# A change to a kernel

A Trainium2 kernel in raw Bass. Each change is traced through the code before it is run; then its result is given, and at the end why.

## The inputs

The reference program's inputs, by name, type and shape:

~~~text
x: float32 [4, 512, 256]
ctx_1024: float32 [4, 512, 256]
g_xattn: float32 [1]
g_ffn: float32 [1]
L0_xattn_Wq: float32 [256, 256]
L0_xattn_bq: float32 [256]
L0_xattn_Wk: float32 [256, 256]
L0_xattn_bk: float32 [256]
L0_xattn_Wv: float32 [256, 256]
L0_xattn_bv: float32 [256]
L0_xattn_Wo: float32 [256, 256]
L0_xattn_bo: float32 [256]
L0_ffn_w_router: float32 [256, 8]
L0_ffn_fc1_w: float32 [8, 256, 512]
L0_ffn_fc2_w: float32 [8, 256, 256]
L0_ffn_gate_w: float32 [256, 512]
L0_ffn_up_w: float32 [256, 512]
L0_ffn_down_w: float32 [512, 256]
~~~

## The kernel

This version passes the check below. Parts that the changes do not touch are left out, as marked.

~~~python
from contextlib import ExitStack
import concourse.bass as bass
from concourse import mybir
P = 128
ALU = mybir.AluOpType
ACT = mybir.ActivationFunctionType
AX = mybir.AxisListType
F32 = mybir.dt.float32
BF16 = mybir.dt.bfloat16
U32 = mybir.dt.uint32
I32 = mybir.dt.int32
def flamingo_layer(nc, x, ctxT, g_xattn, g_ffn, WqT, bq, WkT, bk, WvT, bv, WoT, bo,
                   w_router, fc1_w, fc2_w, gate_w, up_w, down_w, out):
    B, S, D = x.shape
    H = 16
    DK = D // H
# ... lines 17 to 19 left out
    DC = D // P
# ... lines 21 to 25 left out
    G = 4
    NG = H // G
    GROUPS = B * NG
    TERMS = 6
    Q_PART = [0, 1, 2, 0, 1, 0]
    K_PART = [0, 0, 0, 1, 1, 2]
    KS = TERMS * DK
    KM = KS + 2
    VW = 2 * DK
    VS = DK + 1
    VROW = (H - 1) * VS + VW
    SLOTS = (2 * T + E * (P - 1)) // P
    UN = 3
    assert SLOTS % UN == 0
    PASSES = SLOTS // UN
    EPS = 1e-5
    q_scr = nc.dram_tensor("q_parts", (B, 3, D, S), BF16, kind="Internal").ap()
    k_scr = nc.dram_tensor("k_parts", (B, 3, D, S), BF16, kind="Internal").ap()
    CAP = T + P
    SPARE = SLOTS - 2 * T // P
    ROWS = E * CAP + SPARE * P
    DT = D + 2
    slot_x = nc.dram_tensor("slot_x", (ROWS, DT), F32, kind="Internal").ap()
    token_y = nc.dram_tensor("token_y", (2 * T + SLOTS * P, D), F32, kind="Internal").ap()
    with ExitStack() as stack:
        def sb(name, shape, dt=F32):
            return stack.enter_context(nc.sbuf_tensor(name, shape, dt))
        def sem(name):
            return stack.enter_context(nc.semaphore(name))
        def sems(name, n):
# ... lines 56 to 62 stand in the diff
        wgate = sb("wgate", [P, DC, ISH])
        wup = sb("wup", [P, DC, ISH])
        wdown = sb("wdown", [P, IC, D])
        fc2 = sb("fc2", [P, IE // P, E, D])
        bias_qk = sb("bias_qk", [P, 2, DC])
        bias_sc = sb("bias_sc", [P, 2, DC])
        bv_row = sb("bv_row", [P, D])
        bo_row = sb("bo_row", [P, D])
        tg_bo = sb("tg_bo", [P, D])
        gates = sb("gates", [P, 2])
        tg = sb("tg", [P, 2])
        X = sb("X", [P, NT, D])
        CH = sb("CH", [P, NT, DT])
        ZERO = sb("ZERO", [P, DT])
        stats = sb("stats", [P, NT, 6])
        mv = sb("mv", [P, NT, 2])
        var_eps = sb("var_eps", [P, NT])
        rstd = sb("rstd", [P, NT])
        minus_half = sb("minus_half", [P, NT])
        R1 = sb("R1", [P, 8192])
        R2 = sb("R2", [P, 8192])
        R3 = sb("R3", [P, 8192])
        R4 = sb("R4", [P, NT * VROW + 1024])
        PS = stack.enter_context(nc.psum_tensor("PS", [P, 8, 512], F32))
        fc1 = R3[:, :].rearrange("p (c e n) -> p c e n", c=DC, e=E)
# ... lines 88 to 93 stand in the diff
               for g in range(NG)]
        PT = R2[:, :].rearrange("p (k h n) -> p k h n", k=TB, h=G)
        VA = R4[:, 0:NT * VROW].rearrange("p (t w) -> p t w", t=NT)
        OT = [R4[:, NT * VROW + 512 * i:NT * VROW + 512 * (i + 1)] for i in range(2)]
        nmax = sb("nmax", [P, 2, G * TB])
        mparts = sb("mparts", [G * TB, 2, 2, P], BF16)
        rden = sb("rden", [P, 2, TB, G])
        CTT = R4[:, 0:2048].rearrange("p (s c n) -> p s c n", s=2, c=DC)
        H2T = R1[:, 0:4096].rearrange("p (c n) -> p c n", c=DC)
        SG = R2[:, 4096:5120].rearrange("p (s n) -> p s n", s=2)
        HS = R1[:, 4096:8192].rearrange("p (s c n) -> p s c n", s=2, c=IC)
        XG = R4[:, 3072:3072 + UN * DT].rearrange("p (s d) -> p s d", s=UN)
        XGT = R4[:, 768:1536].rearrange("p (s d) -> p s d", s=UN)
        HE = R4[:, 1536:2304].rearrange("p (s d) -> p s d", s=UN)
        HET = R4[:, 2304:3072].rearrange("p (s d) -> p s d", s=UN)
        SE = R2[:, 5120:5888].rearrange("p (s d) -> p s d", s=UN)
        YE = R2[:, 5888:6656].rearrange("p (s d) -> p s d", s=UN)
        GA = R3[:, :].rearrange("p (t k d) -> p t k d", t=NT, k=2)
        LG = sb("LG", [P, NT, E])
        mx8 = sb("mx8", [P, NT, 8])
# ... lines 114 to 126 left out
        spill = sb("spill", [P, SLOTS])
        destf = sb("destf", [P, SLOTS])
        dest = sb("dest", [P, SLOTS], U32)
        cnt_gt = sb("cnt_gt", [P, E, NT])
        tl = sb("tl", [P, 4, E])
        hop = sb("hop", [1, E])
        ge = sb("ge", [P, 2, SLOTS, E])
        eidf = sb("eidf", [P, SLOTS])
        rowf = sb("rowf", [1, SLOTS])
        eid = sb("eid", [1, SLOTS], I32)
        row = sb("row", [1, SLOTS], I32)
        pad = sb("pad", [1, E], I32)
        sc = sb("sc", [P, 4, NT])
        scg = sb("scg", [P, 2, NT])
        w_in = {n: sem(f"w_in_{n}") for n in ("q", "k", "v", "o", "router", "shared", "fc1", "fc2", "bias", "small")}
        x_in = sems("x_in", B)
        ct_in = sems("ct_in", 2)
        const_ready, consts = sem("const_ready"), sem("consts")
        scaled = sem("scaled")
# ... lines 146 to 154 stand in the diff
        ld_group = sems("ld_group", NG)
        kones = sem("kones")
        smax_done, max_ready = sem("smax_done"), sem("max_ready")
        mt_done, m1_ready, m2_ready = sem("mt_done"), sem("m1_ready"), sem("m2_ready")
        m_in = sems("m_in", 2)
        st_done, exp_done, pv_done, ot_ready = sem("st_done"), sem("exp_done"), sem("pv_done"), sem("ot_ready")
        ot_t, rden_ready, ctx_ready = sem("ot_t"), sem("rden_ready"), sem("ctx_ready")
        ct_t, wo_done, x1_ready = (sem(n) for n in ("ct_t", "wo_done", "x1_ready"))
        ctt_ready, h2t_ready = sems("ctt_ready", DC), sems("h2t_ready", DC)
        tg_bo_ready, x_biased = sem("tg_bo_ready"), sem("x_biased")
        h2_ready, h2_t, lg_done, lg_ready = (sem(n) for n in ("h2_ready", "h2_t", "lg_done", "lg_ready"))
        dve_route, chosen, ranked, placed = sem("dve_route"), sem("chosen"), sem("ranked"), sem("placed")
        counted, table_ready, gap_ready, exp_sc = sem("counted"), sem("table_ready"), sem("gap_ready"), sem("exp_sc")
        tokens_in, token_of, dest_ready, combined = (sem(n) for n in ("tokens_in", "token_of", "dest_ready", "combined"))
        zero_ready, zero_out, padded, scattered = sem("zero_ready"), sem("zero_out"), sem("padded"), sem("scattered")
        gu_done, silu_ready, hs_ready, down_done, base_ready = (sem(n) for n in ("gu_done", "silu_ready", "hs_ready", "down_done", "base_ready"))
        xg_in = sems("xg_in", UN)
        xg_t, xgt_ready, h1_done, se_ready, he_ready, he1 = (sem(n) for n in ("xg_t", "xgt_ready", "h1_done", "se_ready", "he_ready", "he1"))
        he_t, het_ready, y_done, y_ready = (sem(n) for n in ("he_t", "het_ready", "y_done", "y_ready"))
        y_out = sems("y_out", UN)
        ga_in = sems("ga_in", B)
        tile_ready, out_done = sem("tile_ready"), sem("out_done")
# ... lines 177 to 191 left out
        EARLY_J = ((0, 0, 0, 0), (0, 0, 0, 0), (2, 2, 2, 2), (2, 2, 3, 3))
# ... lines 193 to 213 left out
        def qk_bank(b, j):
            return 2 + j if b < B - 1 or j < 2 else j - 2
# ... lines 216 to 229 left out
        def _(sp):
            sp.dma_start(CT[:, 0, :, :], ctxT[:, 0:S].rearrange("(c p) n -> p c n", p=P)).then_inc(ct_in[0], 16)
            sp.dma_start(W["k"][:, :, :], WkT.rearrange("(c p) n -> p c n", p=P)).then_inc(w_in["k"], 16)
            sp.dma_start(W["q"][:, :, :], WqT.rearrange("(c p) n -> p c n", p=P)).then_inc(w_in["q"], 16)
# ... lines 234 to 236 left out
            sp.dma_start(W["o"][:, :, :], WoT.rearrange("(c p) n -> p c n", p=P)).then_inc(w_in["o"], 16)
            def store_parts(b):
                for j in range(4):
                    dst = k_scr if j < 2 else q_scr
                    sp.wait_ge(q3_ready, 4 * b + j + 1)
                    sp.dma_start(dst[b, :, (j % 2) * P:(j % 2 + 1) * P, :].rearrange("a p n -> p a n"), QP[:, j, :, :])\
# ... lines 243 to 246 left out
            def load_group(i):
                b, g = divmod(i, NG)
                if i >= NG:
                    sp.wait_ge(st_done, G * TB * (i - NG + 1))
                rows = slice(g * G * DK, (g + 1) * G * DK)
                for t in range(TERMS):
                    sp.dma_start(QS[g][t * DK:(t + 1) * DK, :, :],
                                 q_scr[b, Q_PART[t], rows, :].rearrange("(h d) n -> d h n", h=G)).then_inc(ld_group[g], 16)
                    sp.dma_start(KST[g][t * DK:(t + 1) * DK, :, :],
                                 k_scr[b, K_PART[t], rows, :].rearrange("(h d) n -> d h n", h=G)).then_inc(ld_group[g], 16)
            def load_max(i):
                for part, s in ((0, m1_ready), (1, m2_ready)):
                    sp.wait_ge(s, i + 1)
                    sp.dma_start(QS[i % NG][KS + part:KS + part + 1, :, :].rearrange("p h n -> p (h n)"),
# ... lines 261 to 272 left out
            for i in range(GROUPS):
# ... lines 274 to 277 left out
                if i == 1:
                    for t_, src in ((wgate, gate_w), (wup, up_w), (wdown, down_w)):
                        sp.dma_start(t_[:, :, :], src.rearrange("(c p) n -> p c n", p=P)).then_inc(w_in["shared"], 16)
                    sp.dma_start(wr[:, :, :], w_router.rearrange("(c p) n -> p c n", p=P)).then_inc(w_in["router"], 16)
                if 2 <= i < 2 + E // 2:
                    e = slice(2 * (i - 2), 2 * (i - 1))
                    for c in range(DC):
                        sp.dma_start(fc1[:, c, e, :], fc1_w[e, c * P:(c + 1) * P, :].rearrange("e p n -> p e n"))\
                          .then_inc(w_in["fc1"], 16)
                    for c in range(IE // P):
                        sp.dma_start(fc2[:, c, e, :], fc2_w[e, c * P:(c + 1) * P, :].rearrange("e p n -> p e n"))\
                          .then_inc(w_in["fc2"], 16)
# ... lines 290 to 332 left out
        def _(pool):
            nc.gpsimd.memset(ident[:, :], 0.0).then_inc(const_ready, 1)
            nc.gpsimd.memset(before[:, :], 1.0).then_inc(const_ready, 1)
            nc.gpsimd.memset(ones[:, :], 1.0).then_inc(consts, 1)
            nc.gpsimd.memset(minus_half[:, :], -0.5).then_inc(consts, 1)
            nc.gpsimd.memset(ZERO[:, 0:D], 0.0).then_inc(zero_ready, 1)
            nc.gpsimd.memset(ZERO[:, D:D + 1], 16.0 * T).then_inc(zero_ready, 1)
            nc.gpsimd.memset(ZERO[:, D + 1:DT], -1.0).then_inc(zero_ready, 1)
            nc.gpsimd.iota(spill[:, :], [[P, SLOTS]], base=2 * T, channel_multiplier=1,
                           allow_small_or_imprecise_dtypes=True).then_inc(tokens_in, 1)
            nc.gpsimd.iota(CH[:, :, D], [[2 * P, NT]], base=0, channel_multiplier=2,
                           allow_small_or_imprecise_dtypes=True).then_inc(tokens_in, 1)
            pool.wait_ge(const_ready, 2)
            nc.gpsimd.affine_select(out=ident[:, :], in_=ident[:, :], compare_op=ALU.not_equal, fill=1.0, base=0,
                                    pattern=[[-1, P]], channel_multiplier=1).then_inc(consts, 1)
            nc.gpsimd.affine_select(out=before[:, :], in_=before[:, :], compare_op=ALU.is_gt, fill=0.0, base=0,
                                    pattern=[[1, P]], channel_multiplier=-1).then_inc(consts, 1)
            nc.gpsimd.iota(io8[:, :], [[1, E]], base=0, channel_multiplier=0,
                           allow_small_or_imprecise_dtypes=True).then_inc(consts, 1)
            nc.gpsimd.iota(io16[:, :], [[P, NT]], base=0, channel_multiplier=0,
                           allow_small_or_imprecise_dtypes=True).then_inc(consts, 1)
            nc.gpsimd.iota(io40[:, :], [[1, SLOTS]], base=0, channel_multiplier=0,
                           allow_small_or_imprecise_dtypes=True).then_inc(consts, 1)
            nc.gpsimd.iota(ecap[:, :], [[CAP, E]], base=0, channel_multiplier=0,
# ... lines 357 to 374 stand in the diff
                nc.gpsimd.tensor_tensor(rstd[:, sl], var_eps[:, sl], minus_half[:, sl], ALU.pow).then_inc(ln_rstd, 1)
            def scatter(b):
                pool.wait_ge(tokens_in, 2)
                pool.wait_ge(placed, b + 1)
                for t in range(b * TB, (b + 1) * TB):
                    for k in range(2):
                        nc.gpsimd.indirect_dma_start(slot_x, bass.IndirectOffsetOnAxis(ap=pos[:, t, k:k + 1], axis=0),
                                                     CH[:, t, :], None).then_inc(scattered, 16)
            pool.wait_ge(xn_ready, NT)
            pool.wait_ge(tg_bo_ready, 1)
            for t in range(NT):
                nc.gpsimd.tensor_tensor(X[:, t, :], X[:, t, :], tg_bo[:, :], ALU.add).then_inc(x_biased, 1)
            for b in range(B - 1):
                rstd_second(b)
            scatter(0)
            rstd_second(B - 1)
            for b in range(1, B):
                scatter(b)
            for j in range(SLOTS):
                pool.wait_ge(dest_ready, j + 1)
                pool.wait_ge(y_ready, j + 1)
                nc.gpsimd.indirect_dma_start(token_y, bass.IndirectOffsetOnAxis(ap=dest[:, j:j + 1], axis=0),
                                             YE[:, j % UN, :], None).then_inc(y_out[j % UN], 16)
        @block.scalar
        def _(act):
            act.dma_start(W["v"][:, :, :], WvT.rearrange("(c p) n -> p c n", p=P)).then_inc(w_in["v"], 16)
            act.dma_start(X[:, 0:TB, :], x[0].rearrange("(t p) d -> p t d", p=P)).then_inc(x_in[0], 16)
            for t_, src in ((bv_row[:, :], bv.partition_broadcast(P)), (bias_qk[:, 0, :], bq), (bias_qk[:, 1, :], bk)):
                act.dma_start(t_, src).then_inc(w_in["bias"], 16)
            act.dma_start(X[:, TB:2 * TB, :], x[1].rearrange("(t p) d -> p t d", p=P)).then_inc(x_in[1], 16)
            for t_, src in ((gates[:, 0:1], g_xattn), (gates[:, 1:2], g_ffn), (bo_row[:, :], bo)):
                act.dma_start(t_, src.partition_broadcast(P)).then_inc(w_in["small"], 16)
            act.wait_ge(w_in["bias"], 48)
# ... lines 408 to 413 stand in the diff
                for c in range(DC):
                    act.wait_ge(xt_done, 2 * b + c + 1)
# ... lines 416 to 433 stand in the diff
                    act.wait_ge(m_in[i % 2], 32 * (i // 2))
                nc.scalar.copy(mparts[:, i % 2, 0, :], PS[0:G * TB, 7, 0:P]).then_inc(m1_ready, 1)
            for b in range(B):
                for j in range(4):
                    if j == 1 and b == 0:
                        xnt_copy(0)
                    if j == (2 if b else 3) and b + 1 < B:
                        xnt_copy(b + 1)
                    if b == B - 1 and j == 2:
                        m_first(0)
                    first_part(b, j)
                    if j:
                        second_part(b, j - 1)
                    if j == 1 and b + 2 < B:
                        act.wait_ge(v_done, 2 * (b + 1))
                        act.dma_start(CT[:, b % 2, :, :], ctxT[:, (b + 2) * S:(b + 3) * S]
                                      .rearrange("(c p) n -> p c n", p=P)).then_inc(ct_in[b % 2], 16)
                second_part(b, 3)
            act.wait_ge(w_in["small"], 48)
            nc.scalar.activation(tg[:, :], gates[:, :], ACT.Tanh).then_inc(scaled, 1)
            def out_copy(i):
# ... lines 455 to 457 left out
                nc.scalar.copy(OT[i % 2], PS[:, 6, :]).then_inc(ot_ready, 1)
            def ctt_first(b):
# ... lines 460 to 462 left out
                nc.scalar.copy(ctt(b, 0), PS[:, bank("ctx_t", b, 0), :]).then_inc(ctt_ready[0], 1)
            def h2t_first(b):
                act.wait_ge(h2_t, 2 * b + 1)
                nc.scalar.copy(H2T[:, 0, b * S:(b + 1) * S], PS[:, bank("h2_t", b, 0), :]).then_inc(h2t_ready[0], 1)
# ... lines 467 to 506 left out
            nc.scalar.copy(XGT[:, 0, :], PS[:, 0, 0:D]).then_inc(xgt_ready, 1)
            def hidden_copy(j, u):
                act.wait_ge(he_t, j + 1)
                nc.scalar.copy(HET[:, u, :], PS[:, 4, 0:IE]).then_inc(het_ready, 1)
            def slot_acts(it, u, first, last):
# ... lines 512 to 515 left out
                if not (last and u == UN - 1):
                    act.wait_ge(xg_t, j + 2)
                    nc.scalar.copy(XGT[:, (u + 1) % UN, :], PS[:, 0, 0:D]).then_inc(xgt_ready, 1)
# ... lines 519 to 526 left out
        def _(dve):
            def layernorm(b, n0):
# ... lines 529 to 535 left out
                nc.vector.tensor_scalar(var_eps[:, sl], mv[:, sl, 1], EPS, None, ALU.add).then_inc(ln_ve, 1)
            def normalise(b, n0, dst, ready):
                dve.wait_ge(ln_rstd, n0 + b + 1)
                for t in range(TB):
                    tt = b * TB + t
                    nc.vector.tensor_scalar(dst(t), X[:, tt, :], mv[:, tt, 0:1], rstd[:, tt:tt + 1],
                                            ALU.subtract, ALU.mult).then_inc(ready, 1)
            def one_max(n):
                s, qt = divmod(n, TB)
                i, j = divmod(s, G)
                dve.wait_ge(smax_done, n + 1)
                if n % 16 == 0 and i >= 2:
                    dve.wait_ge(mt_done, i - 1)
                nc.vector.tensor_reduce(nmax[:, i % 2, j * TB + qt:j * TB + qt + 1], PS[:, smax_bank(n), :], AX.X,
                                        ALU.max, negate=True).then_inc(max_ready, 1)
            early = iter(range(EARLY))
            def early_max(count):
                for _ in range(count):
                    one_max(next(early))
            def m_second(i):
# ... lines 556 to 565 stand in the diff
            dve.wait_ge(scaled, 2)
            dve.wait_ge(va_ones, 1)
            for b in range(B):
                if 0 < b < B - 1:
                    dve.wait_ge(xt_done, 2 * b)
# ... lines 571 to 577 stand in the diff
                    nc.vector.tensor_tensor(
                        VA[:, b * TB + t, 0:H * VS].rearrange("p (h w) -> p h w", w=VS)[:, :, 0:DK],
                        PS[:, v_bank(t), (t % 2) * D:(t % 2 + 1) * D].rearrange("p (h w) -> p h w", w=DK),
                        bv_row[:, :].rearrange("p (h w) -> p h w", w=DK), ALU.add).then_inc(va_ready, 1)
                    if t % 2:
                        early_max(EARLY_V[b][t])
                if b == 0:
                    normalise(0, 0, lambda t: XN[:, 0, t, :], xn_ready)
                    dve.wait_ge(x_in[1], 16)
                    layernorm(1, 0)
                    normalise(1, 0, lambda t: XN[:, 1, t, :], xn_ready)
                if b + 2 < B:
                    dve.wait_ge(x_in[b + 2], 16)
                    layernorm(b + 2, 0)
                early_max(EARLY_J[b][0])
# ... lines 593 to 604 stand in the diff
                    one_max(TB * s + qt)
            def denominators(i):
                dve.wait_ge(ot_t, i + 1)
                if i >= 2:
                    dve.wait_ge(ctx_ready, i - 1)
                o = PS[:, 7, :].rearrange("p (q h w) -> p q h w", q=TB, h=G)
                nc.vector.reciprocal(rden[:, i % 2, :, :], o[:, :, :, DK]).then_inc(rden_ready, 1)
            def head_out(i):
                b, g = divmod(i, NG)
                dve.wait_ge(rden_ready, i + 1)
                o = PS[:, 7, :].rearrange("p (q h w) -> p q h w", q=TB, h=G)
                nc.vector.tensor_tensor(
                    CH[:, b * TB:(b + 1) * TB, g * G * DK:(g + 1) * G * DK].rearrange("p q (h w) -> p q h w", h=G),
                    o[:, :, :, 0:DK], rden[:, i % 2, :, :].unsqueeze(3).to_broadcast([P, TB, G, DK]),
                    ALU.mult).then_inc(ctx_ready, 1)
            dve.wait_ge(w_in["small"], 48)
            dve.wait_ge(scaled, 3)
            nc.vector.tensor_scalar(tg_bo[:, :], bo_row[:, :], tg[:, 0:1], None, ALU.mult).then_inc(tg_bo_ready, 1)
            def ctt_second(b):
# ... lines 624 to 627 left out
            def residual(b):
                dve.wait_ge(x_biased, TB * (b + 1))
                for h in range(2):
                    dve.wait_ge(wo_done, 2 * b + h + 1)
                    tt = slice(b * TB + 2 * h, b * TB + 2 * h + 2)
                    nc.vector.scalar_tensor_tensor(out=X[:, tt, :], in0=PS[:, bank("wo", b, h), :].rearrange("p (t d) -> p t d", t=2),
                                                   scalar=tg[:, 0:1], in1=X[:, tt, :], op0=ALU.mult, op1=ALU.add)\
# ... lines 635 to 646 left out
            def hidden(b, c):
# ... lines 648 to 651 left out
                nc.vector.tensor_tensor(HS[:, b % 2, c, :], SG[:, n % 2, :], PS[:, gu_bank(n, 1), :], ALU.mult)\
                    .then_inc(hs_ready, 1)
            def shared_out(b, h):
                dve.wait_ge(down_done, 2 * b + h + 1)
                tt = slice(b * TB + 2 * h, b * TB + 2 * h + 2)
                nc.vector.scalar_tensor_tensor(out=X[:, tt, :], in0=PS[:, 6 + h, :].rearrange("p (t d) -> p t d", t=2),
                                               scalar=tg[:, 1:2], in1=X[:, tt, :], op0=ALU.mult, op1=ALU.add)\
# ... lines 659 to 669 left out
            def choose(b):
# ... lines 671 to 679 left out
                step(nc.vector.tensor_tensor(OHS[:, sl, :], OH[:, sl, 0, :], OH[:, sl, 1, :], ALU.add))
                for t in tiles:
                    ins = nc.vector.tensor_tensor(PRE[:, t + 1, :], PRE[:, t, :], OHS[:, t, :], ALU.add)
# ... lines 683 to 687 left out
            def place(b):
                sl = slice(b * TB, (b + 1) * TB)
                dve.wait_ge(ranked, b + 1)
                step(nc.vector.tensor_tensor(RK[:, :, :], PS[:, bank("rank", b), 0:TB * E].rearrange("p (t e) -> p t e", t=TB),
                                             ecap[:, :].unsqueeze(1).to_broadcast([P, TB, E]), ALU.add))
                step(nc.vector.tensor_tensor(PM[:, sl, :, :], OH[:, sl, :, :],
                                             RK[:, :, :].unsqueeze(2).to_broadcast([P, TB, 2, E]), ALU.mult))
                step(nc.vector.tensor_reduce(posf[:, sl, :], PM[:, sl, :, :], AX.X, ALU.add))
                nc.vector.tensor_copy(pos[:, sl, :], posf[:, sl, :]).then_inc(placed, 1)
                dve.wait_ge(placed, b + 1)
            def tabulate():
# ... lines 699 to 702 left out
                nc.vector.tensor_tensor(pad[:, :], PS[0:1, bank("count", 0), 0:E], ecap[0:1, :], ALU.add).then_inc(table_ready, 1)
                step(nc.vector.tensor_reduce(tl[:, 0, :], cnt_gt[:, :, :], AX.X, ALU.add))
                src = 0
                for n, d in enumerate((1, 2, 4)):
                    to = n + 1
                    many([nc.vector.tensor_copy(tl[:, to, 0:d], tl[:, src, 0:d]),
                          nc.vector.tensor_tensor(tl[:, to, d:E], tl[:, src, d:E], tl[:, src, 0:E - d], ALU.add)])
                    src = to
                many([nc.vector.tensor_scalar(hop[:, :], tl[0:1, 0, :], -float(P), float(CAP), ALU.mult, ALU.add),
                      nc.vector.tensor_tensor(ge[:, 0, :, :], io40[:, :].unsqueeze(2).to_broadcast([P, SLOTS, E]),
                                              tl[:, 3, :].unsqueeze(1).to_broadcast([P, SLOTS, E]), ALU.is_ge)])
                many([nc.vector.tensor_tensor(ge[0:1, 1, :, :], ge[0:1, 0, :, :],
                                              hop[:, :].unsqueeze(1).to_broadcast([1, SLOTS, E]), ALU.mult),
                      nc.vector.tensor_reduce(eidf[:, :], ge[:, 0, :, :], AX.X, ALU.add)])
                step(nc.vector.tensor_reduce(rowf[:, :], ge[0:1, 1, :, :], AX.X, ALU.add))
                nc.vector.scalar_tensor_tensor(out=row[:, :], in0=io40[0:1, :], scalar=float(P), in1=rowf[:, :],
                                               op0=ALU.mult, op1=ALU.add).then_inc(table_ready, 1)
# ... lines 720 to 743 left out
            dve.wait_ge(consts, 9)
            for i in range(GROUPS):
                for kt in range(TB):
                    s = smax_schedule(i, kt)
                    for qt in range(TB):
# ... lines 749 to 756 left out
                        if TB * kt + qt == M2_AT and i + 1 < GROUPS:
                            m_second(i + 1)
# ... lines 759 to 781 left out
            nc.vector.tensor_tensor(sc[:, 0, :], mx8[:, :, 1], mx8[:, :, 0], ALU.subtract).then_inc(gap_ready, 1)
# ... lines 783 to 794 left out
            step(nc.vector.tensor_scalar(sc[:, 2, :], sc[:, 1, :], 1.0, None, ALU.add))
            step(nc.vector.reciprocal(sc[:, 3, :], sc[:, 2, :]))
            step(nc.vector.tensor_tensor(sc[:, 0, :], sc[:, 1, :], sc[:, 3, :], ALU.mult))
            step(nc.vector.tensor_scalar(scg[:, 0, :], sc[:, 3, :], tg[:, 1:2], None, ALU.mult))
            step(nc.vector.tensor_scalar(scg[:, 1, :], sc[:, 0, :], tg[:, 1:2], None, ALU.mult))
# ... lines 800 to 803 left out
            def destination(j):
                u = j % UN
                dve.wait_ge(xg_in[u], 16 * (j // UN + 1))
                nc.vector.scalar_tensor_tensor(out=destf[:, j:j + 1], in0=XG[:, u, D + 1:DT], scalar=eidf[:, j:j + 1],
                                               in1=XG[:, u, D:D + 1], op0=ALU.not_equal, op1=ALU.add).then_inc(token_of, 1)
# ... lines 809 to 812 left out
            for j in range(SLOTS):
# ... lines 814 to 816 left out
                nc.vector.tensor_tensor(HE[:, u, :], SE[:, u, :], PS[:, 1 + u, IE:I2], ALU.mult).then_inc(he_ready, 1)
# ... lines 818 to 825 left out
            def combine(t):
                dve.wait_ge(ga_in[t // TB], 16)
                dve.wait_ge(base_ready, 2 * min(t // TB + 1, B - 1))
                nc.vector.scalar_tensor_tensor(out=X[:, t, :], in0=GA[:, t, 0, :], scalar=scg[:, 0, t:t + 1],
                                               in1=X[:, t, :], op0=ALU.mult, op1=ALU.add).then_inc(combined, 1)
                dve.wait_ge(combined, t + 1)
                nc.vector.scalar_tensor_tensor(out=X[:, t, :], in0=GA[:, t, 1, :], scalar=scg[:, 1, t:t + 1],
                                               in1=X[:, t, :], op0=ALU.mult, op1=ALU.add).then_inc(tile_ready, 1)
# ... lines 834 to 848 left out
        def _(pe):
            mm = nc.tensor.matmul
            pe.wait_ge(consts, 1)
            for _ in range(WARM):
                mm(PS[:, 7, 0:P], ones[:, :], ones[:, :], start=True, stop=True)
            pe.wait_ge(consts, 3)
            def rows_transpose(b):
                for c in range(DC):
                    pe.wait_ge(xn_ready, TB * (b + 1))
                    if b:
                        pe.wait_ge(xnt_ready, 2 * b)
                    pe.wait_ge(va_ready, TB * max(b, 1))
                    for t in range(TB):
                        last = nc.tensor.transpose(PS[:, c, t * P:(t + 1) * P], XN[:, b % 2, t, c * P:(c + 1) * P], ident[:, :])
                    last.then_inc(xt_done, 1)
            def scores_for_max(n):
                s, qt = divmod(n, TB)
                i, j = divmod(s, G)
                b, g = divmod(i, NG)
                if j == 0 and qt == 0:
                    pe.wait_ge(ld_group[g], 16 * 2 * TERMS * (b + 1))
                if n == 1:
                    pe.wait_ge(va_ready, 2 * TB + 2)
                if n == 7:
                    pe.wait_ge(xnt_ready, 2 * B)
# ... lines 874 to 882 stand in the diff
            def max_transpose(i):
                pe.wait_ge(max_ready, TB * G * (i + 1))
                if i >= 2:
                    pe.wait_ge(ctx_ready, i - 1)
                nc.tensor.transpose(PS[0:G * TB, 7, 0:P], nmax[:, i % 2, :], ident[:, :]).then_inc(mt_done, 1)
            early = iter(range(EARLY))
# ... lines 889 to 901 stand in the diff
                pe.wait_ge(ct_in[s], 16 * (b // 2 + 1))
                if b == B - 1:
                    pe.wait_ge(max_ready, 6)
                for t in range(TB):
                    if b:
                        pe.wait_ge(va_ready, TB * (b - 1) + 2 * (t // 2) + 2)
                        pe.wait_ge(xnt_ready, 2 * (b + 1))
                    for c in range(DC):
                        last = mm(PS[:, v_bank(t), (t % 2) * D:(t % 2 + 1) * D], CT[:, s, c, t * P:(t + 1) * P],
# ... lines 911 to 921 stand in the diff
                        rows_transpose(0)
                    if j == (2 if b else 3) and b + 1 < B:
                        rows_transpose(b + 1)
# ... lines 925 to 936 stand in the diff
                                  start=(c == 0), stop=(c == DC - 1))
# ... lines 938 to 953 stand in the diff
                if kt == 0 and i:
                    pe.wait_ge(ot_ready, i)
                if kt == 0 and i == 0:
                    pe.wait_ge(va_ready, TB * B)
                    pe.wait_ge(max_ready, EARLY)
                for j in range(G):
                    last = mm(PS[32 * j:32 * j + VW, 6, :], VA[:, b * TB + kt, (g * G + j) * VS:(g * G + j) * VS + VW], PT[:, kt, j, :],
                              start=(kt == 0), stop=(kt == TB - 1), tile_position=(0, 32 * j))
                last.then_inc(pv_done, 1)
            def out_transpose(i):
                pe.wait_ge(ot_ready, i + 1)
                pe.wait_ge(m2_ready, min(i + 2, GROUPS))
                wait(pe, ctx_ready, i)
                for qt in range(TB):
                    last = nc.tensor.transpose(PS[:, 7, qt * P:(qt + 1) * P], OT[i % 2][:, qt * P:(qt + 1) * P], ident[:, :])
                last.then_inc(ot_t, 1)
            def bank_free(kind, b, part=0):
                n = USERS.index((kind, b, part))
                if n < 3:
# ... lines 973 to 985 left out
            def ctx_transpose(b):
                pe.wait_ge(ctx_ready, NG * (b + 1))
                for c in range(DC):
                    bank_free("ctx_t", b, c)
                    for t in range(TB):
                        last = nc.tensor.transpose(PS[:, bank("ctx_t", b, c), t * P:(t + 1) * P],
                                                   CH[:, b * TB + t, c * P:(c + 1) * P], ident[:, :])
                    last.then_inc(ct_t, 1)
            def out_projection(b):
                pe.wait_ge(w_in["o"], 16)
                for c in range(DC):
                    pe.wait_ge(ctt_ready[c], b + 1)
                for h in range(2):
                    bank_free("wo", b, h)
                    for t in range(2):
                        for c in range(DC):
                            last = mm(PS[:, bank("wo", b, h), t * D:(t + 1) * D],
                                      ctt(b, c)[:, (2 * h + t) * P:(2 * h + t + 1) * P],
                                      W["o"][:, c, :], start=(c == 0), stop=(c == DC - 1))
                    last.then_inc(wo_done, 1)
            def h2_transpose(b):
                pe.wait_ge(h2_ready, TB * (b + 1))
                for c in range(DC):
                    bank_free("h2_t", b, c)
                    for t in range(TB):
                        last = nc.tensor.transpose(PS[:, bank("h2_t", b, c), t * P:(t + 1) * P],
                                                   CH[:, b * TB + t, c * P:(c + 1) * P], ident[:, :])
                    last.then_inc(h2_t, 1)
            def router(b):
                pe.wait_ge(w_in["router"], 16)
                for c in range(DC):
                    pe.wait_ge(h2t_ready[c], b + 1)
                bank_free("router", b)
                for t in range(TB):
                    for c in range(DC):
                        last = mm(PS[:, bank("router", b), t * E:(t + 1) * E], H2T[:, c, b * S + t * P:b * S + (t + 1) * P], wr[:, c, :],
                                  start=(c == 0), stop=(c == DC - 1))
                last.then_inc(lg_done, 1)
            def rank(b):
                sl = slice(b * TB, (b + 1) * TB)
                at = PS[:, bank("rank", b), 0:TB * E]
                pe.wait_ge(chosen, b + 1)
                bank_free("rank", b)
                mm(at, before[:, :], OHS[:, sl, :].rearrange("p t e -> p (t e)"), start=True, stop=False)
                mm(at, ones[:, :], PRE[:, sl, :].rearrange("p t e -> p (t e)"), start=False, stop=True).then_inc(ranked, 1)
            def tail(n):
                if n == 0:
                    ctx_transpose(0)
                if n == 1:
                    out_projection(0)
                if n == 2:
                    ctx_transpose(1)
                if n == 3:
                    out_projection(1)
                if n == 4:
                    h2_transpose(0)
                    ctx_transpose(2)
                if n == 5:
# ... lines 1044 to 1050 stand in the diff
                if i < NG:
                    pe.wait_ge(kones, g + 1)
                def scores(kt, j):
                    n = G * (TB * i + kt) + j
                    if n >= 3:
                        pe.wait_ge(exp_done, n - 2)
                    mm(PS[:, n % 3, :], KST[g][0:KM, j, kt * P:(kt + 1) * P], QS[g][0:KM, j, :],
                       start=True, stop=True).then_inc(st_done, 1)
                for kt in range(TB):
                    s = smax_schedule(i, kt)
                    mx = [lambda n=TB * s + qt: scores_for_max(n) for qt in range(TB)] if s is not None else \
                        [lambda: None] * TB
                    scores(kt, 0)
                    scores(kt, 1)
                    mx[0]()
                    scores(kt, 2)
                    mx[1]()
                    if kt:
                        values(i, kt - 1)
                    elif i:
# ... lines 1071 to 1084 left out
            def gate_up(b, c):
                n = IC * b + c
                if n == 0:
                    pe.wait_ge(w_in["shared"], 48)
# ... lines 1089 to 1093 left out
                if c == 0:
                    for d in range(DC):
# ... lines 1096 to 1098 left out
                for k, w in enumerate((wgate, wup)):
                    for d in range(DC):
                        last = mm(PS[:, gu_bank(n, k), :], w[:, d, c * P:(c + 1) * P], H2T[:, d, b * S:(b + 1) * S],
                                  start=(d == 0), stop=(d == DC - 1))
                last.then_inc(gu_done, 1)
            def down(b):
                for c in range(IC):
# ... lines 1106 to 1108 left out
                    for t in range(TB):
                        if b and c == 0:
                            pe.wait_ge(base_ready, 2 * (b - 1) + t // 2 + 1)
                        last = mm(PS[:, 6 + t // 2, (t % 2) * D:(t % 2 + 1) * D], HS[:, b % 2, c, t * P:(t + 1) * P],
                                  wdown[:, c, :], start=(c == 0 and t % 2 == 0), stop=(c == IC - 1), skip_group_check=True)
                        if t % 2 and c == IC - 1:
                            last.then_inc(down_done, 1)
            def count():
                pe.wait_ge(placed, B)
                bank_free("count", 0)
                mm(PS[:, bank("count", 0), 0:E], ones[:, :], PRE[:, NT, :], start=True, stop=True).then_inc(counted, 1)
# ... lines 1120 to 1142 left out
            pe.wait_ge(w_in["fc1"], 16 * DC * E // 2)
            pe.wait_ge(w_in["fc2"], 16 * (IE // P) * E // 2)
# ... lines 1145 to 1149 left out
            def transpose_rows(it, u):
                pe.wait_ge(xg_in[u], (it + 1) * 16)
                wait(pe, xgt_ready, it * UN + u)
                for c in range(DC):
                    last = nc.tensor.transpose(PS[:, 0, c * P:(c + 1) * P], XG[:, u, c * P:(c + 1) * P], ident[:, :])
                last.then_inc(xg_t, 1)
            def transpose_hidden(j, u):
                pe.wait_ge(he_ready, j + 1)
                wait(pe, het_ready, j)
                for c in range(IE // P):
                    last = nc.tensor.transpose(PS[:, 4, c * P:(c + 1) * P], HE[:, u, c * P:(c + 1) * P], ident[:, :])
                last.then_inc(he_t, 1)
            def second_product(j, u):
# ... lines 1163 to 1165 left out
                for c in range(IE // P):
                    last = mm(PS[:, 5 + u, 0:D], HET[:, u, c * P:(c + 1) * P], fc2[:, c, e, :],
                              start=(c == 0), stop=(c == IE // P - 1))
                last.then_inc(y_done, 1)
            def slot_matmuls(it, u, first, last):
# ... lines 1171 to 1174 left out
                for c in range(DC):
                    last_mm = mm(PS[:, 1 + u, :], XGT[:, u, c * P:(c + 1) * P], fc1[:, c, e, :],
                                 start=(c == 0), stop=(c == DC - 1))
# ... lines 1178 to 1213 left out
def kernel(**inputs):
# ... lines 1215 to 1218 left out
    B, S, D = a['x'].shape
# ... lines 1220 to 1238 left out
~~~

## The check

Each version is built for the chip and then run in the instruction-level simulator with its race detector on. The run must end, and the outputs must be finite and agree with the reference within bounds. A version can fail by a data race, a semaphore race, a deadlock, NaN or inf, wrong values, a read of memory that it has not written, or a refusal by the build. The simulator fills memory that was never written with NaN and refuses most reads of bytes that still belong to an earlier tile.

## Change 1, to the kernel above

~~~diff
--- before.py
+++ after.py
@@ -56,7 +56,6 @@
             return [sem(f"{name}{i}") for i in range(n)]
         ident = sb("ident", [P, P])
         before = sb("before", [P, P])
-        less = sb("less", [P, 2, P], BF16)
         ones = sb("ones", [P, P])
         W = {n: sb(f"w_{n}", [P, DC, D]) for n in "qkvo"}
         wr = sb("wr", [P, DC, E])
@@ -88,6 +87,7 @@
         XN = R2[:, 0:2048].rearrange("p (s t d) -> p s t d", s=2, t=TB)
         XNT = R2[:, 2048:4096].rearrange("p (s c n) -> p s c n", s=2, c=DC)
         CT = R2[:, 4096:6144].rearrange("p (s c n) -> p s c n", s=2, c=DC)
+        REST = R3[:, 0:2048].rearrange("p (j n) -> p j n", j=4)
         QP = R3[:, 5120:8192].bitcast(BF16).rearrange("p (j a n) -> p j a n", j=4, a=3)
         QS = [R1[:, 1024 * g:1024 * (g + 1)].bitcast(BF16).rearrange("p (h n) -> p h n", h=G) for g in range(NG)]
         KST = [R1[:, 4096 + 1024 * g:4096 + 1024 * (g + 1)].bitcast(BF16).rearrange("p (h n) -> p h n", h=G)
@@ -146,9 +146,9 @@
         ln_stats, ln_mv, ln_ve, ln_rstd = sem("ln_stats"), sem("ln_mv"), sem("ln_ve"), sem("ln_rstd")
         xn_ready, xt_done, xnt_ready = sem("xn_ready"), sem("xt_done"), sem("xnt_ready")
         qk_done, v_done = sem("qk_done"), sem("v_done")
-        less_ready = sem("less_ready")
+        wq_scaled = sem("wq_scaled")
         q1_ready, q2_ready, q3_ready = (sem(n) for n in ("q1_ready", "q2_ready", "q3_ready"))
-        less1_done, less2_done = sem("less1_done"), sem("less2_done")
+        rest_ready = sem("rest_ready")
         qp_out = sems("qp_out", 4)
         va_ready = sem("va_ready")
         va_ones = sem("va_ones")
@@ -357,18 +357,26 @@
                            allow_small_or_imprecise_dtypes=True).then_inc(consts, 1)
             nc.gpsimd.memset(PRE[:, 0, :], 0.0).then_inc(consts, 1)
             nc.gpsimd.memset(VA[:, :, :], 1.0).then_inc(va_ones, 1)
-            pool.wait_ge(consts, 3)
-            nc.gpsimd.tensor_scalar(less[:, 0, :], ident[:, :], -1.0, None, ALU.mult).then_inc(less_ready, 1)
-            nc.gpsimd.tensor_scalar(less[:, 1, :], ident[:, :], -4.0, None, ALU.mult).then_inc(less_ready, 1)
+            pool.wait_ge(consts, 2)
             pool.wait_ge(va_ones, 1)
-            for b in range(B):
+            def rstd_first(b):
                 pool.wait_ge(ln_ve, b + 1)
                 sl = slice(b * TB, (b + 1) * TB)
                 nc.gpsimd.tensor_tensor(rstd[:, sl], var_eps[:, sl], minus_half[:, sl], ALU.pow).then_inc(ln_rstd, 1)
-            for g in range(NG):
-                pool.wait_ge(kones, g) if g else pool.wait_ge(ln_rstd, B)
-                nc.gpsimd.memset(KST[g][KS:KM, :, :], 1.0).then_inc(kones, 1)
-            pool.wait_ge(kones, NG)
+            def third_part(b, j):
+                pool.wait_ge(q2_ready, 4 * b + j + 1)
+                nc.gpsimd.tensor_tensor(QP[:, j, 2, :], REST[:, j, :], QP[:, j, 1, :], ALU.subtract).then_inc(q3_ready, 1)
+            rstd_first(0)
+            rstd_first(1)
+            for b in range(B):
+                if b + 2 < B:
+                    rstd_first(b + 2)
+                for j in range(4):
+                    third_part(b, j)
+                pool.wait_ge(q3_ready, 4 * (b + 1))
+                nc.gpsimd.memset(KST[b][KS:KM, :, :], 1.0).then_inc(kones, 1)
+                pool.wait_ge(kones, b + 1)
+            assert NG == B
             def rstd_second(b):
                 pool.wait_ge(ln_ve, B + b + 1)
                 sl = slice(b * TB, (b + 1) * TB)
@@ -408,6 +416,9 @@
             nc.scalar.activation(bias_sc[:, 0, :], bias_qk[:, 0, :], ACT.Copy, scale=0.25).then_inc(scaled, 1)
             nc.scalar.activation(bias_sc[:, 1, :], bias_qk[:, 1, :], ACT.Copy).then_inc(scaled, 1)
             act.wait_ge(scaled, 2)
+            act.wait_ge(w_in["q"], 16)
+            for c in range(DC):
+                nc.scalar.activation(W["q"][:, c, :], W["q"][:, c, :], ACT.Copy, scale=0.25).then_inc(wq_scaled, 1)
             def xnt_copy(b):
                 if b >= 2:
                     act.wait_ge(qk_done, 4 * (b - 1))
@@ -416,18 +427,15 @@
                     nc.scalar.copy(XNT[:, b % 2, c, :], PS[:, c, :]).then_inc(xnt_ready, 1)
             def bias_of(j):
                 return bias_sc[:, 1 - j // 2, j % 2:j % 2 + 1]
-            def scale_of(j):
-                return 1.0 if j < 2 else 0.25
             def first_part(b, j):
                 act.wait_ge(qk_done, 4 * b + j + 1)
                 if b:
                     act.wait_ge(qp_out[j], 16 * b)
                 nc.scalar.activation(QP[:, j, 0, :], PS[:, qk_bank(b, j), :], ACT.Identity, bias=bias_of(j),
-                                     scale=scale_of(j)).then_inc(q1_ready, 1)
+                                     scale=1.0).then_inc(q1_ready, 1)
             def second_part(b, j):
-                act.wait_ge(less1_done, 4 * b + j + 1)
-                nc.scalar.activation(QP[:, j, 1, :], PS[:, qk_bank(b, j), :], ACT.Identity, bias=bias_of(j),
-                                     scale=scale_of(j)).then_inc(q2_ready, 1)
+                act.wait_ge(rest_ready, 4 * b + j + 1)
+                nc.scalar.copy(QP[:, j, 1, :], REST[:, j, :]).then_inc(q2_ready, 1)
             def m_first(i):
                 act.wait_ge(mt_done, i + 1)
                 if i >= 2:
@@ -556,10 +564,13 @@
                 dve.wait_ge(m1_ready, i + 1)
                 nc.vector.tensor_tensor(mparts[:, i % 2, 1, :], PS[0:G * TB, 7, 0:P], mparts[:, i % 2, 0, :],
                                         ALU.subtract).then_inc(m2_ready, 1)
-            def third_part(b, j):
-                dve.wait_ge(less2_done, 4 * b + j + 1)
-                nc.vector.tensor_scalar(QP[:, j, 2, :], PS[:, qk_bank(b, j), :], 1.0 if j < 2 else 0.25,
-                                        bias_sc[:, 1 - j // 2, j % 2:j % 2 + 1], ALU.mult, ALU.add).then_inc(q3_ready, 1)
+            def rest(b, j):
+                dve.wait_ge(q1_ready, 4 * b + j + 1)
+                if b:
+                    dve.wait_ge(q3_ready, 4 * (b - 1) + j + 1)
+                nc.vector.scalar_tensor_tensor(out=REST[:, j, :], in0=PS[:, qk_bank(b, j), :],
+                                               scalar=bias_sc[:, 1 - j // 2, j % 2:j % 2 + 1], in1=QP[:, j, 0, :],
+                                               op0=ALU.add, op1=ALU.subtract).then_inc(rest_ready, 1)
             dve.wait_ge(x_in[0], 16)
             layernorm(0, 0)
             dve.wait_ge(w_in["bias"], 48)
@@ -571,7 +582,7 @@
                     normalise(b + 1, 0, lambda t: XN[:, (b + 1) % 2, t, :], xn_ready)
                 for t in range(TB):
                     if b and t in (1, 2):
-                        third_part(b - 1, t + 1)
+                        rest(b - 1, t + 1)
                     if t % 2 == 0:
                         early_max(EARLY_V[b][t])
                     dve.wait_ge(v_done, 2 * b + t // 2 + 1)
@@ -593,12 +604,12 @@
                 early_max(EARLY_J[b][1])
                 if b == B - 1:
                     m_second(0)
-                third_part(b, 0)
+                rest(b, 0)
                 early_max(EARLY_J[b][2])
-                third_part(b, 1)
+                rest(b, 1)
                 early_max(EARLY_J[b][3])
             for j in (2, 3):
-                third_part(B - 1, j)
+                rest(B - 1, j)
             early_max(EARLY - sum(map(sum, EARLY_V + EARLY_J)))
             def head_max(s):
                 for qt in range(TB):
@@ -874,9 +885,9 @@
                 if n == 12:
                     pe.wait_ge(va_ready, 3 * TB + 2)
                 if n in (13, 14):
-                    pe.wait_ge(q3_ready, 4 * (B - 2) + n - 10)
+                    pe.wait_ge(rest_ready, 4 * (B - 2) + n - 10)
                 if n == EARLY:
-                    pe.wait_ge(q3_ready, 4 * (B - 1) + 2)
+                    pe.wait_ge(rest_ready, 4 * (B - 1) + 2)
                 wait(pe, max_ready, max_user(n))
                 mm(PS[:, smax_bank(n), :], QS[g][0:KS, j, qt * P:(qt + 1) * P], KST[g][0:KS, j, :],
                    start=True, stop=True).then_inc(smax_done, 1)
@@ -889,13 +900,6 @@
             def early_scores(count):
                 for _ in range(count):
                     scores_for_max(next(early))
-            def less_first(b, j):
-                pe.wait_ge(q1_ready, 4 * b + j + 1)
-                mm(PS[:, qk_bank(b, j), :], less[:, j // 2, :], QP[:, j, 0, :], start=False, stop=True, skip_group_check=True).then_inc(less1_done, 1)
-            def less_second(b, j):
-                pe.wait_ge(q2_ready, 4 * b + j + 1)
-                mm(PS[:, qk_bank(b, j), :], less[:, j // 2, :], QP[:, j, 1, :], start=False, stop=True, skip_group_check=True).then_inc(less2_done, 1)
-            pe.wait_ge(less_ready, 2)
             for b in range(B):
                 s = b % 2
                 pe.wait_ge(w_in["v"], 16)
@@ -911,11 +915,6 @@
                                   W["v"][:, c, :], start=(c == 0), stop=(c == DC - 1))
                     if t % 2:
                         last.then_inc(v_done, 1)
-                    if b and t == 0:
-                        less_first(b - 1, 3)
-                        less_second(b - 1, 2)
-                    if b and t == 1:
-                        less_second(b - 1, 3)
                     early_scores(EARLY_V[b][t])
                 for j in range(4):
                     if j == 1 and b == 0:
@@ -925,12 +924,15 @@
                     if j == 2:
                         pe.wait_ge(xnt_ready, 2 * (b + 1))
                     if b:
-                        pe.wait_ge(q3_ready, 4 * (b - 1) + j + 1)
+                        pe.wait_ge(rest_ready, 4 * (b - 1) + j + 1)
                     if b == B - 1 and j == 2:
                         pe.wait_ge(va_ready, TB * B)
                     if b == B - 1 and j == 3:
                         pe.wait_ge(max_ready, 12)
-                    pe.wait_ge(w_in["k" if j < 2 else "q"], 16)
+                    if j < 2:
+                        pe.wait_ge(w_in["k"], 16)
+                    else:
+                        pe.wait_ge(wq_scaled, DC)
                     w, src = (W["k"], CT) if j < 2 else (W["q"], XNT)
                     for c in range(DC):
                         last = mm(PS[:, qk_bank(b, j), :], w[:, c, (j % 2) * P:(j % 2 + 1) * P], src[:, s, c, :],
@@ -938,16 +940,8 @@
                     last.then_inc(qk_done, 1)
                     if b == B - 1 and j == 2:
                         max_transpose(0)
-                    if j:
-                        less_first(b, j - 1)
-                    if j >= 2:
-                        less_second(b, j - 2)
                     early_scores(EARLY_J[b][j])
-            less_first(B - 1, 3)
-            less_second(B - 1, 2)
-            early_scores(1)
-            less_second(B - 1, 3)
-            early_scores(1)
+            early_scores(2)
             def values(i, kt):
                 b, g = divmod(i, NG)
                 pe.wait_ge(exp_done, G * (TB * i + kt + 1))
@@ -1044,7 +1038,7 @@
                     router(0)
                     out_projection(2)
             pe.wait_ge(consts, 9)
-            pe.wait_ge(q3_ready, 4 * B)
+            pe.wait_ge(rest_ready, 4 * B)
             for i in range(GROUPS):
                 b, g = divmod(i, NG)
                 pe.wait_ge(m_in[i % 2], 32 * (i // 2 + 1))
~~~

### Trace

1. Hunks in order.
 - `less` (SBUF) goes.
 - `REST = R3[:, 0:2048]`, four F32 blocks of 512 columns, arrives.
 - Semaphores `less_ready`, `less1_done` and `less2_done` give way to `wq_scaled` and `rest_ready`.
 - Pool: the `less` products go, the own wait falls from `consts` 3 to 2, `rstd_first` is split, `third_part` moves here, and the `KST[b]` memsets move between batches.
 - ACT: `W["q"]` is scaled by 0.25 in place, `first_part` uses scale 1.0, and `second_part` copies `REST`.
 - DVE: `rest(b, j)` replaces `third_part`.
 - PE: the subtracting matmuls go, bank waits move from `q3_ready` to `rest_ready`, and the q product waits `wq_scaled`.

2. Space and aliasing. `less` frees 512 bytes per partition and `REST` is a view, so SBUF shrinks. `QP` is R3 5120:8192, disjoint from 0:2048. `fc1` covers all of R3: its load at i=2 writes columns 0:1024 and 4096:5120, and at i=3 it writes 1024:2048 and 5120:6144. Can it overwrite `REST` before the last Pool read? `store_parts(3)` on the same SP stream waits `q3_ready` up to 16, and `q3_ready` is raised by the Pool instruction that reads `REST`. The call sites are left out. However, the i=3 load also overwrites `QP` at 5120:6144, so the passing code needs those stores behind it. For the i=2 load of columns 0:1024, the printed lines do not show the call place. That small uncertainty remains.

3. Pool constants. `consts` is raised in Pool order by `ones`, then `minus_half`, then `ident`. `rstd_first` needs `minus_half`, which is increment 2, and the new wait is 2. No other engine raises `consts`. PE still waits 3 for `ident` and 9 later. The removed `less_ready` guarded only `less`.

4. Pool order against DVE. Pool runs `rstd_first(0)`, `rstd_first(1)`, `rstd_first(2)`, then `third_part(0, 0..3)`. DVE at b=0 normalises 0 and 1, does `layernorm(2, 0)`, then `rest(0,0)` and `rest(0,1)`. `rstd_first(2)` needs `ln_ve` 3, which comes before those rests. At b=1 DVE normalises batch 2 with `ln_rstd` 3, which Pool raised before any third part. It then runs `rest(0,2)` at t=1 and `rest(0,3)` at t=2, so `q3_ready` reaches 4. `rstd_first(3)` needs `ln_ve` 4, from DVE after the V loop of b=1. DVE needs `ln_rstd` 4 only at the start of b=2. Pool has by then passed `third_part(0,3)`, whose input came at b=1 t=2. No cycle closes.

5. The per-part chain. For (0,0): `qk_done` 1, ACT raises `q1_ready` 1, DVE raises `rest_ready` 1, ACT raises `q2_ready` 1 in `second_part`, Pool raises `q3_ready` 1, then SP stores. Middle, (2,2): `first_part` needs `qp_out[2]` 32; `rest` needs `q1_ready` 11 and `q3_ready` 7. The latter is `third_part(1,2)`, fed by `rest(1,2)` at DVE b=2 t=1, long before b=3 t=1. Last, (3,3): `rest` needs `q1_ready` 16 and `q3_ready` 12; ACT's closing `second_part(3, 3)` waits `rest_ready` 16 and Pool `q2_ready` 16. ACT at b=1 first waits `rest_ready` 4 for `second_part(0,3)`, and DVE gives it at b=1 t=2 needing only `q1_ready` 4 and V sums. Each new counter has one incrementing engine, in order (0,0), (0,1), and so on, so a wait names one increment.

6. Reuse of `REST[:, j]`. Its readers are ACT's copy and Pool's subtract. Pool waits `q2_ready`, so `q3_ready` follows both readers; the next writer waits `q3_ready, 4 * (b - 1) + j + 1`. That closes the overwrite.

7. Reuse of `QP`. DVE now reads `QP[:, j, 0, :]`. The next `first_part` waits `qp_out[j]` at 16b, whose store follows `q3_ready`, which follows `q2_ready`, which follows `rest_ready`. Pool's write of slot 2 follows `q2_ready`, after the same ACT wait. Ordered transitively.

8. PSUM. `second_part` and `third_part` no longer read the bank, so the last reader is `rest`, which itself follows ACT's read through `q1_ready`. PE rewrites bank 2+j after `rest_ready, 4 * (b - 1) + j + 1`. Does a read by `rest` overlap any PE write of its bank? Early score n=13 waits 11 and n=14 waits 12, parts (2,2) and (2,3) in banks 4 and 5; n==EARLY waits 14 for banks 2 and 3; the main scores in banks 0 to 2 wait 16. For b=3, banks 0 and 1 still have `xnt_ready` 8, `va_ready` 16 and `max_ready` 12. The Trainium skill forbids two engines on one bank and quadrant at once; these waits keep them apart.

9. Waits that left with the subtracting matmuls: `less1_done` and `less2_done` ordered ACT and DVE around PE's updates, which are gone. PE's `q1_ready` and `q2_ready` waits guarded the moving operands of those matmuls. DVE keeps its sequence: `rest` stands exactly where `third_part` stood, so the early maxima keep their places and `early_scores(2)` issues the same two scores. `smax_bank` is unseen; `max_user` still guards each score.

10. `W["q"]`. DMA raises `w_in["q"]` 16, ACT waits it and scales both chunks, and PE's first q product waits `wq_scaled` 2. Could b=1 scale again? The loop stands outside the batch loop, so once only. The x loads issued by ACT precede this wait in its stream, and the SP load depends on nothing from ACT.

11. Values. (0.25 Wq)x + 0.25 bq equals the old scaled form; `bias_sc[:, 0]` is already quartered and `bias_of(2)` picks index 0. `rest` is (PSUM + bias) − bf16 part in F32, and the next parts split that remainder. Sign and scale agree.

12. Operand legality. `rest` has one PSUM input plus SBUF inputs, all starting at partition 0. Pool's subtract touches only SBUF, as required, since GpSimd cannot access PSUM. Mixed F32 and BF16 inputs in a subtract appear in `m_second` on DVE; the Trainium skill does not say that Pool differs.

13. `kones`. `KST[b][KS:KM]` is partitions 96:98; the group loads write 0:96 and early scores read 0:KS. The four memsets occur for b=0..3, with NG = 4, and PE waits `kones, g + 1`. The last follows `q3_ready` 16, which does not depend on the main loop. `rstd_second` comes after `xn_ready` NT, hence after all first normalisations.

14. Weighing: no cycle, unordered access or wrong factor appears. The riskiest new access is `REST` under the later `fc1` load, closed by `sp.wait_ge(q3_ready, 4 * b + j + 1)` provided `store_parts(3)` precedes it; reuse between batches is closed by the `q3_ready` wait in `rest`. The forecast is that the version passes.

Verdict before the run: it passes the check (chance of passing: 86 in 100).

### Result

The version deadlocked.

~~~text
DeadlockException: Deadlock detected!
simulate(): machine quiescent with 23 timeline(s) still parked — deadlock:
  core 0 I-1138: parked on SemWait { wait: SyncWait { sync_type: semaphore, id: 132, ant_name: Some("rest_ready"), wait_mode: sem_ge_imm, wait_value: Some(13), wait_reg: None }, receive_overhead_ns: 8 }
  core 0 I-124: parked on SemWait { wait: SyncWait { sync_type: semaphore, id: 147, ant_name: Some("m1_ready"), wait_mode: sem_ge_imm, wait_value: Some(1), wait_reg: None }, receive_overhead_ns: 0 }
  core 0 I-2337: parked on SemWait { wait: SyncWait { sync_type: semaphore, id: 147, ant_name: Some("m1_ready"), wait_mode: sem_ge_imm, wait_value: Some(1), wait_reg: None }, receive_overhead_ns: 7 }
  core 0 I-4025: parked on SemWait { wait: SyncWait { sync_type: semaphore, id: 145, ant_name: Some("max_ready"), wait_mode: sem_ge_imm, wait_value: Some(17), wait_reg: None }, receive_overhead_ns: 29 }
[cut]
~~~

## Trying a fix

At `b == B - 1`, a ring closes between ACT and DVE. The message's `rest_ready` 13 is ACT's `second_part(3, 0)`: 4 * 3 + 0 + 1. ACT reaches it at j=1, before `m_first(0)` at j=2, which raises `m1_ready` to 1. DVE calls `m_second(0)`, which waits for `m1_ready` 1, before `rest(3, 0)`, which would raise `rest_ready` to 13. The other `m1_ready` wait fits `load_max(0)`; `max_ready` 17 is likely a PE score behind the stopped maxima. The change made `second_part` wait for DVE instead of PE's `less1_done`, but left the new producer behind `m_second(0)`. A repair must issue `rest(3, 0)` first. Swapping the two DVE calls leaves ACT's order alone. The other printed `rest` calls have no `m_second` ahead that needs a later `m_first`.

~~~diff
--- before.py
+++ after.py
@@ -603,7 +603,7 @@
                 early_max(EARLY_J[b][0])
                 early_max(EARLY_J[b][1])
+                rest(b, 0)
                 if b == B - 1:
                     m_second(0)
-                rest(b, 0)
                 early_max(EARLY_J[b][2])
                 rest(b, 1)
~~~

`rest(3, 0)` needs `q1_ready` 13 and `q3_ready` 9, both independent of `m_second(0)`. It releases ACT to `m_first(0)`, whose `m1_ready` then releases DVE. `rest(3, 1)` still follows, and ACT wants it only after `m_first(0)`. No count or space changes. The remaining risk is a fault hidden so far, chiefly the `fc1` load over `REST` at i=2, whose order after `store_parts(3)` rests on left-out lines; a pass is likely. Chance of passing: 82 in 100.

The patched version passed the check.

The run confirms the swap and shows no second fault; the patched version was not run on a chip. The patch cures: DVE's order changes, and the only thing given up is `m_second(0)`'s place before `rest(3, 0)`. "A repair must issue `rest(3, 0)` first" is too strong: ACT could run `m_first(0)` before `second_part(3, 0)` (not run). The readings of `max_ready` 17 and the `fc1` order are guesses at left-out lines.

## Why change 1 failed

The rule is from the code: each engine's stream stops at its wait, so nothing that stands later in that stream can help to satisfy it. Before the change PE broke the chain: `less_first` waited only for ACT's own `q1_ready`, so no DVE call on the same part stood between ACT's two steps on it. A chip would hang too (not run): the Trainium skill's page on hangs names an unsatisfiable set of semaphore waits as a cause.

The trace in hindsight. Step 9 is true as stated but was taken as proof of safety: "`rest` stands exactly where `third_part` stood, so the early maxima keep their places". Its position was unchanged but its consumer was not: `third_part` ended a part's arithmetic, while `rest` feeds ACT's next `second_part`. `m_second(0)`, which stands just before `rest(b, 0)` at b = B - 1, was not tried against ACT's order.

Step 5 jumped from part (2,2) to (3,3) and skipped (3,0). It also placed `second_part(0, 3)` at b = 1, whereas that call ends ACT's pass through b = 0. Its "needing only `q1_ready` 4 and V sums" leaves out the waits of `normalise` for batch 2, which stand before that `rest` in DVE's stream; they close no ring. The waits that it lists for (3,3) are right, but the failing version never reached them. Step 4's "No cycle closes" holds for Pool and DVE, the pair it examined; step 14's "no cycle" is false, and so is its forecast.

Writing ACT's and DVE's calls for b = 3 side by side would have shown the fault.

To carry over. When an engine's work turns from the end of a chain into a link that another engine waits for, list the streams of the engines on that chain for every kind of trip, the special-cased ones included (here `b == B - 1`), and check each wait against what stands before its producer.
